# A change to a kernel

A Trainium2 kernel in raw Bass. Each change is traced through the code before it is run; then its result is given, and at the end why.

## The inputs

The reference program's inputs, by name, type and shape:

~~~text
x: float32 [16, 56, 256]
ctx_2048: float32 [16, 1500, 256]
L0_attn_w_qkv: float32 [768, 256]
L0_attn_w_out: float32 [256, 256]
L0_attn_w_c1: float32 [64, 256]
L0_attn_w_c2: float32 [1, 64]
L0_xattn_wq: float32 [256, 256]
L0_xattn_bq: float32 [256]
L0_xattn_wkv: float32 [512, 256]
L0_xattn_bkv: float32 [512]
L0_xattn_wp: float32 [256, 256]
L0_xattn_bp: float32 [256]
L0_ffn_gate_w: float32 [256, 8]
L0_ffn_gate_b: float32 [8]
L0_ffn_w1: float32 [8, 256, 1024]
L0_ffn_b1: float32 [8, 1024]
L0_ffn_w2: float32 [8, 1024, 256]
L0_ffn_b2: float32 [8, 256]
~~~

## The kernel

This version passes the check below. Parts that the changes do not touch are left out, as marked.

~~~python
from contextlib import ExitStack
import math
import numpy as np
import concourse.bass as bass
from concourse import mybir
ALU = mybir.AluOpType
ACT = mybir.ActivationFunctionType
AX = mybir.AxisListType
F32 = mybir.dt.float32
F32R = mybir.dt.float32r
BF16 = mybir.dt.bfloat16
F16 = mybir.dt.float16
U32 = mybir.dt.uint32
I32 = mybir.dt.int32
B, S, D = 16, 56, 256
M = 1500
H, DH = 16, 16
E, F = 8, 1024
P = 128
CH = D // P
SP = 64
TILES = B * SP // P
# ... lines 23 to 26 left out
PAIRS = H // 2
QW = 2 * S
VW = DH + 1
CHUNKS, MC = 3, 500
# ... lines 31 to 33 left out
FT = F // P
A_STEPS = 15
GT = 2 * B * S // P + E - 1
REGION = B * S // P
XT = E * REGION + GT - 2 * B * S // P
DUMP = XT * P
ROUTE = 14
EARLY = 5
XW = D + 4
# ... lines 43 to 45 left out
W_UP = 32.0
# ... lines 47 to 49 left out
BANK_O = 5
BANK_KV = 6
XG_BANK, H_BANK = 0, 1
Y_BANKS = (6, 5)
BANK_A = 7
W_BANKS = ((BANK_S + 1, BANK_S + 2), (BANK_T, BANK_T + 1))
def decoder_layer(nc, x_tok, x_T, ctx_T, w_qkv_T, w_out_T, wq, bq_row, w_kv_T, bk_col, bv_row, wp, bp_row,
                  gate_w, gate_b_row, w1, b1, w2, b2, rope_cos, rope_sin, head_mask, pair_mask, causal, ident, iota_row, sel,
                  before, valid, dump, iota_tiles, out):
    with ExitStack() as ctx:
        def sb(name, shape, dt=F32):
            return ctx.enter_context(nc.sbuf_tensor(name, shape, dt))[:]
        def sem(name):
            return ctx.enter_context(nc.semaphore(name))
        ps = ctx.enter_context(nc.psum_tensor("ps", [P, 8, 512], F32))
        id32 = sb("id32", [P, P])
# ... lines 66 to 73 left out
        before16 = sb("before16", [P, P], BF16)
        ones16 = sb("ones16", [P, P], BF16)
# ... lines 76 to 85 left out
        e_tab = sb("e_tab", [P, GT], I32)
# ... lines 87 to 101 left out
        zeros = sb("zeros", [P, XW])
# ... lines 103 to 118 left out
        g_den = sb("g_den", [P, 4])
        g_rec = sb("g_rec", [P, 4])
        g_gate = sb("g_gate", [P, 4])
        g_spare = sb("g_spare", [P, 4])
        g_token = sb("g_token", [P, 4], U32)
        whole = sb
        attention = ExitStack()
        def sb(name, shape, dt=F32):
            return attention.enter_context(nc.sbuf_tensor(name, shape, dt))[:]
# ... lines 128 to 140 left out
        a_x = sb("a_x", [P, D])
        a_xT = sb("a_xT", [P, CH, P])
# ... lines 143 to 155 stand in the diff
        v_sb = sb("v_sb", [P, 2, M // MT, H, VW])
        cos_sb = sb("cos_sb", [P, DH])
# ... lines 158 to 165 left out
        id_f16 = sb("id_f16", [P, QW], F16)
        nm_row = sb("nm_row", [P, KA + 1], F16)
# ... lines 168 to 210 left out
        w_am = sm[:, 0:CH, 0:2]
        w_s = sm[:, CH:2 * CH, 0:2]
# ... lines 213 to 234 stand in the diff
        dec_in = sem("dec_in")
        small_in = sem("small_in")
# ... lines 237 to 326 left out
        p_dve = sem("p_dve")
        p_pe = sem("p_pe")
# ... lines 329 to 343 stand in the diff
        y_lo_done = sem("y_lo_done")
        row_kept = sem("row_kept")
# ... lines 346 to 348 left out
        spare_zeroed = sem("spare_zeroed")
        scattered = sem("scattered")
        scattered_last = sem("scattered_last")
# ... lines 352 to 358 stand in the diff
        tx_done = sem("tx_done")
        xgT_done = sem("xgT_done")
        m1_done = sem("m1_done")
        b1_out = sem("b1_out")
        gelu_done = sem("gelu_done")
        m2_done = sem("m2_done")
        y_ready = sem("y_ready")
# ... lines 366 to 370 left out
        f_rstd = sem("f_rstd")
        f_out = [sem(f"f_out{q}") for q in range(TILES // 2)]
# ... lines 373 to 378 stand in the diff
        FOR_KV = [(wkv_raw, w_kv_T), (bk_sb[:], bk_col), (bv_b[:], bv_row)]
        FOR_DEC = [(wqkv_sb[:], w_qkv_T), (cos_sb[:], rope_cos), (sin_sb[:], rope_sin), (id32[:], ident),
# ... lines 381 to 386 left out
        W_GRID, W_INT, W_SCALED = (2, 10), (6, 17), 17
        UNIT = ((0, 0), (0, 2), (0, 1), (0, 3), (1, 2), (1, 0), (2, 0), (1, 3), (1, 1), (2, 2), (2, 3), (2, 1))
# ... lines 389 to 394 stand in the diff
            return ps[:, H_BANK + t // 2, D * (t % 2):D * (t % 2) + D]
        def key_place(par, c, g):
            return g if g == 1 else 2 * ((par + c) % 2)
# ... lines 398 to 413 left out
        at = {}
        @block.vector
        def _(dve):
            V = nc.vector
            dve.wait_ge(kv_in, 16 * len(FOR_KV))
            V.tensor_scalar(bk_sb[:], bk_sb[:], W_UP, None, ALU.mult).then_inc(bk_scaled, 1)
            V.tensor_scalar(wkv_hi[:], wkv_raw, W_UP, None, ALU.mult).then_inc(set_dve, 1)
            dve.wait_ge(set_dve, 1)
            V.scalar_tensor_tensor(wkv_lo[:], wkv_raw, W_UP, wkv_hi[:], ALU.mult, ALU.subtract).then_inc(set_dve, 1)
            def weights_grid(n):
# ... lines 424 to 431 left out
                V.tensor_tensor(w_t[n], w_nat[n], rs.unsqueeze(2).to_broadcast(shape), ALU.mult).then_inc(set_dve, 1)
            def weights_int8(n):
# ... lines 434 to 437 left out
                V.tensor_scalar(w_int[n], w_t[n], ROUND + 127.0, ROUND, ALU.min, ALU.subtract).then_inc(set_dve, 1)
                for c in range(CH):
                    V.tensor_scalar(w_diag[n][:, c], id32[:], w_s[:, c, n:n + 1], None, ALU.mult).then_inc(set_dve, 1)
# ... lines 441 to 446 left out
            def unit_step(b, par, u):
                c, g = UNIT[u]
                if g in KEYS:
# ... lines 450 to 452 left out
                    V.scalar_tensor_tensor(k_two[:, i, 1], ps[:, BANK_KV, 0:MC], bk_sb[:, g:g + 1], k_two[:, i, 0],
                                           ALU.add, ALU.subtract).then_inc(unit_out, 1)
# ... lines 455 to 573 left out
            def b_step(k, t):
# ... lines 575 to 661 left out
            def ends_of(counts):
                src = counts
                for i, step in enumerate((1, 2, 4)):
                    own(V.tensor_tensor(scan_e[:, i % 2, 4:], scan_e[:, src, 4:], scan_e[:, src, 4 - step:4 + E - step], ALU.add))
                    settle()
                    src = i % 2
# ... lines 668 to 696 left out
            def late_table():
                late = slice(EARLY, GT)
                few = slice(0, GT - EARLY)
                shape = [P, GT - EARLY, E]
                own(V.tensor_scalar(n_late[:], ps[:, BANK_A, E:2 * E], 1.0 / P, (P - 1.0) / P - 0.5 + 0.5 / P, ALU.mult, ALU.add))
                settle()
                own(V.tensor_scalar(n_late[:], n_late[:], ROUND, ROUND, ALU.add, ALU.subtract))
                settle()
                own(V.tensor_tensor(scan_e[:, 2, 4:], n_late[:], taken[:, 0:E], ALU.subtract))
                own(V.tensor_tensor(shift[:], taken[:, 1:E + 1], taken[:, 0:E], ALU.subtract))
                settle()
                own(V.tensor_tensor(n_late[:], shift[:], scan_e[:, 2, 4:], ALU.subtract))
                ends = ends_of(2)
                own(V.tensor_tensor(e_cmp[:], iota_t[:, few].unsqueeze(2).to_broadcast(shape),
                                    ends.unsqueeze(1).to_broadcast(shape), ALU.is_ge))
                settle()
                own(V.tensor_reduce(e_sum[:, late], e_cmp[:], AX.X, ALU.add))
                own(V.tensor_tensor(e_done[:], e_cmp[:], n_late[:].unsqueeze(1).to_broadcast(shape), ALU.mult))
                settle()
                own(V.tensor_scalar(e_tab[:, late], e_sum[:, late], E - 1.0, None, ALU.min))
                own(V.tensor_reduce(t_done[:, late], e_done[:], AX.X, ALU.add))
                own(V.scalar_tensor_tensor(t_row[:, late], e_sum[:, late], float(REGION), iota_t[:, few], ALU.mult, ALU.add))
                settle()
                own(V.scalar_tensor_tensor(r_tab[:, late], t_row[:, late], taken[:, 0:1], t_done[:, late], ALU.add, ALU.add))
                at["late tiles known"] = n[0]
# ... lines 722 to 767 left out
            V.tensor_tensor(ctx_lo[:, 0], ctx_raw[:, 0], ctx_hi[:, 0], ALU.subtract).then_inc(ctx_lo_done, 1)
# ... lines 769 to 793 left out
            V.tensor_scalar(base8[:], iota8[:], float(REGION * P), None, ALU.mult).then_inc(set_dve, 1)
# ... lines 795 to 806 left out
            for it in range(1, TILES - 1):
                batch(2 * it, 0, it, it + 1, True, it - 1)
                batch(2 * it + 1, 1, it, it + 1, True, it - 1)
            batch(B - 2, 0, TILES - 1, None, True, TILES - 2)
            batch(B - 1, 1, TILES - 1, None, False, TILES - 2)
            def xgT_step(g):
# ... lines 813 to 829 stand in the diff
                V.reciprocal(g_rec[:, one], g_den[:, one]).then_inc(gate_step, 1)
                dve.wait_ge(gate_step, 5 * g + 4)
                V.tensor_tensor(g_gate[:, one], g_num[:, one], g_rec[:, one], ALU.mult).then_inc(gate_step, 1)
            def y_step(g):
                q = g % 4
                e = dve.value_load(e_tab[0:1, g:g + 1], min_val=0, max_val=E - 1)
# ... lines 836 to 849 stand in the diff
            o_step(last)
            xgT_step(1)
# ... lines 852 to 887 stand in the diff
                                    ALU.add, ALU.is_equal).then_inc(hot_made, 1)
            def y_parts(k):
                g = GT - 2 + k
                dve.wait_ge(y_ready, g + 1)
                V.tensor_copy(y_hi[:, k], y_sb[:, g % 2]).then_inc(y_hi_done, 1)
                dve.wait_ge(y_hi_done, k + 1)
                V.tensor_tensor(y_lo[:, k], y_sb[:, g % 2], y_hi[:, k].bitcast(F32), ALU.subtract).then_inc(y_lo_done, 1)
# ... lines 895 to 907 stand in the diff
            h_lo_step(GT - 1, slice(4, FT), 1)
            y_step(GT - 2)
            y_parts(0)
            hot_step(1)
            y_step(GT - 1)
            y_parts(1)
            def normalise(q):
                dve.wait_ge(f_rstd, q + 1)
                for t in (2 * q, 2 * q + 1):
                    V.tensor_scalar(o_all[:, t], last_sum(t), mv8[:, t, 0:1], sm[:, 5, t:t + 1],
                                    ALU.subtract, ALU.mult).then_inc(f_out[q], 1)
            for q in range(TILES // 2):
                two = slice(2 * q, 2 * q + 2)
# ... lines 921 to 934 left out
        def _(sp):
            for dst, src in FOR_KV:
                sp.dma_start(dst, src[:]).then_inc(kv_in, 16)
            def load_x(t, first=False):
                if not first:
                    sp.wait_ge(a_y_done, t)
                sp.dma_start(a_x[:], x_tok[bass.ds(t, 1)].rearrange("a p n -> (a p) n")).then_inc(x_in, 16)
                sp.dma_start(a_xT[:], x_T[bass.ds(t, 1)].rearrange("a p c n -> (a p) c n")).then_inc(x_in, 16)
            def load_ctx(b, j, c, first=False):
                if not first:
                    sp.wait_ge(ctx_lo_done, CHUNKS * b + c - 1)
                sp.dma_start(ctx_raw[:, (CHUNKS * j + c) % 2], ctx_T[bass.ds(b, 1), c].rearrange("a p c n -> (a p) c n")).then_inc(ctx_in[(CHUNKS * j + c) % 2], 16)
# ... lines 947 to 957 left out
            for dst, src in FOR_DEC:
                sp.dma_start(dst, src[:]).then_inc(dec_in, 16)
            for n, src in enumerate((wq, wp)):
                sp.dma_start(w_nat[n], src[:]).then_inc(w_nat_in, 16)
            load_ctx(0, 0, 1, True)
            for dst, src in SMALL:
                sp.dma_start(dst, src[:]).then_inc(small_in, 16)
# ... lines 965 to 967 left out
            sp.dma_start(k_st[KS:KA].rearrange("p a r n -> p (a r) n")[:, 1:, 0:M],
                         k_st[KS:KA, 0, 0:1, 0:M].to_broadcast([KA - KS, 2 * PAIRS - 1, M])).then_inc(ones_in, 16)
# ... lines 970 to 979 left out
            def clear(rows, done, it, q):
                sp.dma_start(rows[bass.ds(it, 1), :, 2 * q:2 * q + 2].rearrange("a p e n -> (a p) e n"),
                             zeros[:].unsqueeze(1).to_broadcast([P, 2, XW])).then_inc(done, 16)
            def keep_x2(t, kept):
                sp.wait_ge(b_x2_kept, kept)
                sp.dma_start(sums_tiles[bass.ds(t, 1)].rearrange("a p n -> (a p) n"),
                             acc[:, bass.ds(t, 1)].rearrange("p a n -> p (a n)")).then_inc(sums_set, 16)
            def two_batches(it, first=False, last=False):
                for j in range(2):
                    b, b_next = 2 * it + 1 + j, 2 * it + 2 + j
                    for u in KEY_UNITS:
                        if u == 8 and j == 1 and not last:
                            load_x(it + 2)
                        keys(b, 1 - j, u)
                        if u == 0 and j == 0 and not first:
# ... lines 995 to 1000 stand in the diff
                            load_ctx(b_next, j, (0, 5, 8).index(u))
            two_batches(0, first=True)
# ... lines 1003 to 1030 stand in the diff
                    sp.wait_ge(row_read, g - 1)
                sp.dma_start(xg[:, g % 2], xs_tiles[rows].rearrange("a p n -> (a p) n")).then_inc(xg_in[g % 2], 16)
            sp.wait_ge(st_done, CHUNKS * PAIRS * (B - 1))
            sp.wait_ge(p_dve, at["early tiles known"])
# ... lines 1035 to 1041 left out
            sp.dma_start(b2_all[:], b2.unsqueeze(0).to_broadcast([P, E, D])).then_inc(b2_in, 16)
            for g in range(2, EARLY):
# ... lines 1044 to 1046 left out
            sp.dma_start(sums_tiles[TILES - 1], acc[:, TILES - 1]).then_inc(sums_last, 16)
            sp.wait_ge(p_dve, at["late tiles known"])
            sp.wait_ge(spare_zeroed, 16)
            sp.wait_ge(scattered_last, 16 * 2)
# ... lines 1051 to 1057 stand in the diff
            for q in range(TILES // 2):
                two = slice(2 * q, 2 * q + 2)
# ... lines 1060 to 1064 left out
        def _(pool):
# ... lines 1066 to 1068 left out
            nc.gpsimd.memset(ones16[:], 1.0).then_inc(set_pool, 1)
            nc.gpsimd.memset(zeros[:], 0.0).then_inc(set_pool, 1)
# ... lines 1071 to 1079 left out
            nc.gpsimd.memset(v_sb[:, 0, :, :, DH:VW], W_UP).then_inc(set_pool, 1)
# ... lines 1081 to 1091 left out
            def kbd_step(t, batches=(0, 1)):
                pool.wait_ge(a_qkT_done, t + 1)
                for g in range(CH):
                    for j in batches:
                        nc.gpsimd.tensor_tensor(
                            a_kbd[:, j, g],
                            a_qkT[:, CH + g, SP * j:SP * j + SP].unsqueeze(1).to_broadcast([P, HG, SP]),
                            hmask[:].unsqueeze(2).to_broadcast([P, HG, SP]), ALU.mult).then_inc(a_kbd_done, 1)
# ... lines 1100 to 1102 left out
            def b_rstd_step(t):
                pool.wait_ge(b_ln, 3 * t + 3)
                nc.gpsimd.tensor_tensor(b_rstd[:], b_ve[:], neg_half[:, 0:1], ALU.pow).then_inc(b_rstd_done, 1)
            def qbd_step(t, j, h, first=False):
                if j == 0:
                    pool.wait_ge(a_qlo_done, 2 * t + h + 1)
                if not first and h == 0:
                    pool.wait_ge(st_done, CHUNKS * PAIRS * (2 * t + j - 1))
                nc.gpsimd.tensor_tensor(
# ... lines 1112 to 1117 stand in the diff
            nc.gpsimd.tensor_copy(id_f16[:], id32[:, 0:QW]).then_inc(set_pool, 1)
            kbd_step(0, (1,))
            pool.wait_ge(small_in, 16 * len(SMALL))
            nc.gpsimd.tensor_copy(before16[:], before32).then_inc(set_pool, 1)
# ... lines 1122 to 1125 left out
            qbd_step(0, 0, 1, True)
            for h in range(2):
# ... lines 1128 to 1133 stand in the diff
                    scatter(it - 2)
                if it > 0:
# ... lines 1136 to 1147 stand in the diff
                for h in range(2):
                    qbd_step(it + 1, 1, h)
            def scatter(t):
                pool.wait_ge(tail_set, 5)
                pool.wait_ge(route, ROUTE * t + 3)
                nc.gpsimd.tensor_tensor(rows_all[:, t, D + 1:D + 2], euler[:], r_gap[:], ALU.pow).then_inc(p_pool, 1)
                pool.wait_ge(xs_zeroed, 16 * 4 * min(t + 1, REGION))
                pool.wait_ge(route, ROUTE * t + 13)
                pool.wait_ge(p_pool, t + 1)
                pool.wait_ge(b_x2_kept, t + 1)
                for k in range(2):
                    nc.gpsimd.indirect_dma_start(
                        out=xs, out_offset=bass.IndirectOffsetOnAxis(ap=slot_scatter[:, t, k:k + 1], axis=0),
                        in_=rows_all[:, t], in_offset=None).then_inc(scattered if t < TILES - 1 else scattered_last, 16)
# ... lines 1162 to 1172 stand in the diff
            ctx_lo_step(B - 1, 1, 1)
            scatter(TILES - 3)
# ... lines 1175 to 1185 stand in the diff
            for q in range(TILES // 2):
                two = slice(2 * q, 2 * q + 2)
# ... lines 1188 to 1190 left out
        def _(act):
            def copy(dst, src):
                return nc.scalar.copy(dst, src)
            def weights_step(n):
                act.wait_ge(set_pe, 2 * n + 2)
                copy((wqqT, wpqT)[n][:], ps[:, W_BANKS[n][0]].bitcast(BF16)[:, 0:CH * D].rearrange("p (c n) -> p c n", c=CH)).then_inc(set_act, 1)
                act.wait_ge(set_pe, 2 * n + 3)
                copy((swq_b, swp_b)[n][:], ps[:, W_BANKS[n][1], 0:D]).then_inc(set_act, 1)
# ... lines 1199 to 1218 left out
            def row_step(b, par, p):
                act.wait_ge(row_done, PAIRS * b + p + 1)
                copy(qbd[KS:KA, par, p].rearrange("p h s -> p (h s)"),
                     ps[KS:KA, BANK_T + CHUNKS * p % 2, TPC * QW:TPC * QW + S].bitcast(F16)).then_inc(row_out, 1)
            def exp_step(b, p, g):
                n = CHUNKS * p + g
                act.wait_ge(st_done, CHUNKS * PAIRS * b + n + 1)
                nc.scalar.activation(pT[0:MT, (PAIRS * b + p) % 3, TPC * g:TPC * g + TPC],
                                     ps[0:MT, BANK_T + n % 2, 0:TPC * QW].rearrange("p (t n) -> p t n", t=TPC),
                                     ACT.Exp, scale=1.0 / W_UP).then_inc(exp_done, 1)
            def oT_step(b, half):
                act.wait_ge(pv_done, PAIRS * b + 4 * half + 4)
                copy(oT_sb[:, b % 2, 4 * half:4 * half + 4], ps[:, BANK_O, 0:4 * QW].rearrange("p (c n) -> p c n", c=4)).then_inc(oT_done, 1)
            def a_step(k, t):
                if k == 1:
                    act.wait_ge(a_v_done, t + 1)
                    for j in range(2):
                        for hp in range(2):
                            src = ps[SP * j:SP * j + SP, BANK_A, 0:D].rearrange("p (r h d) -> p r h d", r=PAIRS, h=2)
                            copy(a_vb[SP * hp:SP * hp + SP, :, j, DH * hp:DH * hp + DH], src[:, :, hp]).then_inc(a_vb_done, 1)
                elif k == 2:
                    act.wait_ge(a_tqk_done, t + 1)
                    copy(a_qkT, ps[:, home(k, t)].rearrange("p (c n) -> p c n", c=4)).then_inc(a_qkT_done, 1)
# ... lines 1242 to 1244 left out
                elif k in (5, 6):
                    act.wait_ge(a_tp_done, 2 * t + k - 4)
                    copy(a_pT[:, 4 * (k - 5):4 * (k - 5) + 4], ps[:, home(k, t)].rearrange("p (c n) -> p c n", c=4)).then_inc(a_pT_done, 1)
                elif k == 8:
                    act.wait_ge(a_to_done, t + 1)
                    copy(a_oT, ps[:, BANK_A, 0:D].rearrange("p (c n) -> p c n", c=CH)).then_inc(a_oT_done, 1)
# ... lines 1251 to 1260 left out
            def b_step(k, t):
                if k == 1:
                    act.wait_ge(b_toq_done, t + 1)
                    copy(b_oqT, ps[:, BANK_A].bitcast(BF16)[:, 0:D].rearrange("p (c n) -> p c n", c=CH)).then_inc(b_oqT_done, 1)
                elif k == 4:
                    act.wait_ge(b_tx2_done, t + 1)
                    copy(b_x2T, ps[:, BANK_A, 0:D].rearrange("p (c n) -> p c n", c=CH)).then_inc(b_x2T_done, 1)
                    copy(acc[:, bass.ds(t, 1)].rearrange("p a n -> p (a n)"), b_x2).then_inc(b_x2_kept, 1)
# ... lines 1269 to 1321 left out
            copy(b1_col[:].rearrange("p e f -> p (e f)"), ps[:, W_BANKS[1][1], D:D + E * FT]).then_inc(b1_out, 1)
# ... lines 1323 to 1333 left out
            nc.scalar.activation(warm[:], b1_col[:, 0, 0:1], ACT.Gelu_apprx_tanh)
            def gelu_half(g, i):
                par = g % 2
                if i == 0:
                    act.wait_ge(p_dve, at["early tiles known"] if g < EARLY else at["late tiles known"])
                e = act.value_load(e_tab[0:1, g:g + 1], min_val=0, max_val=E - 1)
                if g >= 2:
                    act.wait_ge(m2_done, g - 1)
# ... lines 1342 to 1378 stand in the diff
                for t in (2 * q, 2 * q + 1):
                    nc.scalar.activation(o_all[:, t], last_sum(t), ACT.Identity, bias=sm[:, 6, t:t + 1]).then_inc(f_centre, 1)
                for t in (2 * q, 2 * q + 1):
                    act.wait_ge(f_centre, t + 1 - q)
                    nc.scalar.activation(o_all[:, t], o_all[:, t], ACT.Copy, scale=sm[:, 5, t:t + 1]).then_inc(f_out[q], 1)
        @block.tensor
        def _(pe):
            mm = nc.tensor.matmul
            def transpose(dst, src, n):
                return nc.tensor.transpose(dst, src, (id16 if src.dtype == BF16 else id32)[0:n, 0:n])
            def weights_step(n):
# ... lines 1390 to 1402 left out
                mm(ps[:, W_BANKS[n][1], 0:D], ones[:], w_diag[n].rearrange("p c n -> p (c n)"), start=True, stop=True).then_inc(set_pe, 1)
            SPLIT = ((0, 0), (0, 1), (1, 0))
# ... lines 1405 to 1570 left out
            def b_step(k, t, beside=False):
                A = ps[:, BANK_A]
                if k == 1:
                    if beside:
                        pe.wait_ge(a_masked, 2 * t + 6)
                    elif t == TILES - 1:
                        pe.wait_ge(p_dve, at["early tiles known"])
                    pe.wait_ge(b_oq_done, t + 1)
                    for c in range(CH):
                        last = transpose(A.bitcast(BF16)[:, P * c:P * c + P], b_oq[:, P * c:P * c + P], P)
                    last.then_inc(b_toq_done, 1)
                elif k == 2:
                    if beside:
                        pe.wait_ge(a_masked, 2 * t + 6)
                    pe.wait_ge(b_oqT_done, t + 1)
                    for c in range(CH):
                        last = mm(A[:, 0:D], b_oqT[:, c], wpqT[:, c], start=(c == 0), stop=(c == CH - 1))
                    last.then_inc(b_p_done, 1)
                elif k == 4:
                    if beside:
                        pe.wait_ge(a_oT_done, t + 3)
                    pe.wait_ge(b_x2_done, t + 1)
                    for c in range(CH):
                        last = transpose(A[:, P * c:P * c + P], b_x2[:, P * c:P * c + P], P)
                    last.then_inc(b_tx2_done, 1)
                elif k == 5:
                    if beside:
                        pe.wait_ge(a_y_done, t + 3)
                    pe.wait_ge(b_x2T_done, t + 1)
                    for c in range(CH):
                        last = mm(A[:, 0:E], b_x2T[:, c], gw_sb[:, c], start=(c == 0), stop=(c == CH - 1))
                    last.then_inc(b_gate_done, 1)
                elif k == 7:
                    if beside:
                        pe.wait_ge(a_q1_done, t + 3)
                    pe.wait_ge(route, ROUTE * t + 7)
                    last = mm(A[:, 0:E], before16[:], oh16[:], start=True, stop=(t == 0))
                    if t > 0:
                        last = mm(A[:, 0:E], ones16[:], ohsum[:], start=False, stop=True)
                    last.then_inc(p_pe, 1)
# ... lines 1611 to 1615 left out
            def batch(b, j, t_next, units_on, t_before):
                for slot in range(1, PAIRS + 1):
# ... lines 1618 to 1645 left out
                    else:
# ... lines 1647 to 1655 left out
                        if t_next is None and PAIRS * j + slot == 11:
                            mm(ps[:, BANK_KV, 0:E], ones16[:], oh16[:], start=True, stop=False)
                            mm(ps[:, BANK_KV, 0:E], ones16[:], ohsum[:], start=False, stop=True).then_inc(count_early, 1)
# ... lines 1659 to 1681 left out
            for it in range(1, TILES - 1):
                batch(2 * it, 0, it + 1, True, it - 1)
                batch(2 * it + 1, 1, it + 1, True, it - 1)
            batch(B - 2, 0, None, True, TILES - 2)
            batch(B - 1, 1, None, False, TILES - 2)
            def expert_of(g):
                return pe.value_load(e_tab[0:1, g:g + 1], min_val=0, max_val=E - 1)
            def tx(g):
                if g == 0:
# ... lines 1691 to 1743 stand in the diff
            for p in (PAIRS - 2, PAIRS - 1):
                pv(B - 1, 1, p)
# ... lines 1746 to 1788 stand in the diff
                    pe.wait_ge(y_lo_done, k + 1)
                    mm(last_sum(t), token_hot[:, k, t], y_hi[:, k], start=False, stop=False)
# ... lines 1791 to 1796 stand in the diff
            spread(0, 1)
            spread(1, 0)
# ... lines 1799 to 1803 left out
def dump_rows():
    row, tile, choice = np.ogrid[0:P, 0:TILES, 0:2]
    return np.where(row % SP < S, 0, DUMP + (choice * TILES + tile) * P + row).astype(np.float32)
# ... lines 1807 to 1855 left out
~~~

## The check

Each version is built for the chip and then run in the instruction-level simulator with its race detector on. The run must end, and the outputs must be finite and agree with the reference within bounds. A version can fail by a data race, a semaphore race, a deadlock, NaN or inf, wrong values, a read of memory that it has not written, or a refusal by the build. The simulator fills memory that was never written with NaN and refuses most reads of bytes that still belong to an earlier tile.

## Change 1, to the kernel above

~~~diff
--- before.py
+++ after.py
@@ -143,13 +143,11 @@
         a_xqT = sb("a_xqT", [P, CH, P], BF16)
         wkv_hi = sb("wkv_hi", [P, CH, 2 * D], F16)
         wkv_lo = sb("wkv_lo", [P, CH, 2 * D], F16)
-        sb("beside_wkv", [P, CH, D], F32)
-        sb("beside_wkv2", [P, CH, D], F32)
+        w_hl = sb("w_hl", [P, 2, F], F16)
         ctx_raw = sb("ctx_raw", [P, 2, CH, MC])
         ctx_hi = sb("ctx_hi", [P, 2, CH, MC], F16)
-        sb("beside_ctx", [P, CH, MC])
         ctx_lo = sb("ctx_lo", [P, 2, CH, MC], F16)
-        sb("beside_ctx2", [P, CH, MC])
+        w_raw = sb("w_raw", [P, 2, F])
         k_st = sb("k_st", [KA, 2, PAIRS, M + 4], F16)
         k_two = sb("k_two", [P, CH + 1, 2, MC], F16)
         q_st = sb("q_st", [KS, PAIRS, P], F16)
@@ -213,22 +211,23 @@
         w_rs = sm[:, 2 * CH:3 * CH, 0:2]
         attention.close()
         sb = whole
-        w2_sb = sb("w2_sb", [P, E, FT, D])
-        sb("to_keys", [P, 496])
-        w1_sb = sb("w1_sb", [P, 2, CH, F])
+        w2_sb = sb("w2_sb", [P, E, 2, 2 * F], F16)
+        sb("to_keys", [P, 544])
+        w1_sb = sb("w1_sb", [P, 2, CH, 2 * F], F16)
         xg = sb("xg", [P, 2, XW])
-        xgT = sb("xgT", [P, 2, CH, P])
+        xgT_hi = sb("xgT_hi", [P, 2, CH, P], F16)
+        xgT_lo = sb("xgT_lo", [P, 2, CH, P], F16)
         y_sb = sb("y_sb", [P, 2, D])
-        w2_hi = sb("w2_hi", [P, 2, FT, D], F32R)
-        h_hi = sb("h_hi", [P, 2, FT, P], F32R)
-        sb("to_values", [P, 248])
+        to_odd = sb("to_odd", [P, 376])
+        h_hi = sb("h_hi", [P, 2, FT, P], F16)
+        h_lo = sb("h_lo", [P, 2, FT, P], F16)
+        acc_odd = sb("acc_odd", [P, TILES, D])
+        sb("to_values", [P, 1920])
         b2_all = sb("b2_all", [P, E, D])
         hT = sb("hT", [P, 2, FT, P])
         g_b2 = sb("g_b2", [P, 4, D])
         token_row = sb("token_row", [P, P])
         token_hot = sb("token_hot", [P, 2, TILES, P], F32R)
-        w2_lo = sb("w2_lo", [P, 2, FT, D], F32R)
-        h_lo = sb("h_lo", [P, 2, FT, P], F32R)
         y_hi = sb("y_hi", [P, 2, D], F32R)
         y_lo = sb("y_lo", [P, 2, D], F32R)
         kv_in = sem("kv_in")
@@ -329,15 +328,16 @@
         p_pool = sem("p_pool")
         count_early = sem("count_early")
         w2_in = sem("w2_in")
-        w2_ahead = sem("w2_ahead")
         route = sem("route")
         w1_in = [sem(f"w1_in{i}") for i in range(2)]
         xs_zeroed = sem("xs_zeroed")
         sums_set = sem("sums_set")
         sums_last = sem("sums_last")
         row_made = sem("row_made")
-        w2_hi_done = sem("w2_hi_done")
-        w2_lo_done = sem("w2_lo_done")
+        raw_in = [sem(f"raw_in{k}") for k in range(2)]
+        w_parts_made = sem("w_parts_made")
+        w_parts_out = sem("w_parts_out")
+        odd_in = sem("odd_in")
         h_hi_done = sem("h_hi_done")
         h_lo_done = sem("h_lo_done")
         y_hi_done = sem("y_hi_done")
@@ -352,7 +352,7 @@
         xg_in = [sem(f"xg_in{i}") for i in range(2)]
         b1_in = sem("b1_in")
         b2_in = sem("b2_in")
-        added = sem("added")
+        added = [sem(f"added{k}") for k in range(2)]
         gate_step = sem("gate_step")
         gate_done = sem("gate_done")
         row_read = sem("row_read")
@@ -373,6 +373,10 @@
         k_dram = nc.dram_tensor("k_dram", (CH + 1, P, 2, MC), F16).ap()
         xs = nc.dram_tensor("xs", (DUMP + 2 * TILES * P, XW), F32).ap()
         sums = nc.dram_tensor("sums", ((TILES + 1) * P, D), F32).ap()
+        sums_odd = nc.dram_tensor("sums_odd", ((TILES + 1) * P, D), F32).ap()
+        w1_parts = nc.dram_tensor("w1_parts", (E, CH, P, 2 * F), F16).ap()
+        w2_parts = nc.dram_tensor("w2_parts", (E, 2, P, 2 * F), F16).ap()
+        odd_tiles = sums_odd.rearrange("(t p) n -> t p n", p=P)
         sums_tiles = sums.rearrange("(t p) n -> t p n", p=P)
         xs_tiles = xs[0:DUMP].rearrange("(g p) n -> g p n", p=P)
         xs_rows = xs[0:E * REGION * P].rearrange("(e i p) n -> i p e n", e=E, i=REGION)
@@ -389,6 +393,8 @@
         KEY_UNITS = [u for u in range(UNITS) if UNIT[u][1] in KEYS]
         C_FREE = (9 - UNITS, 0, 4)
         W2_AHEAD = (1, 2, 1, 1, 2, 1)
+        PIECES = [(2, e, i) for e in range(E // 2) for i in range(2)] + [(1, e, i) for e in range(E) for i in range(CH)] \
+            + [(2, e, i) for e in range(E // 2, E) for i in range(2)]
         def home(k, t):
             return BANK_S if t == 0 and k in (2, 4, 6) else BANK_A
         def last_sum(t):
@@ -813,17 +819,20 @@
                 dve.wait_ge(tx_done, g + 1)
                 if g < 2:
                     dve.wait_ge(st_done, CHUNKS * PAIRS * (B - 1))
-                V.tensor_copy(xgT[:, g % 2], ps[:, XG_BANK, 0:D].rearrange("p (c n) -> p c n", c=CH)).then_inc(xgT_done, 1)
+                src = ps[:, XG_BANK, 0:D].rearrange("p (c n) -> p c n", c=CH)
+                V.tensor_copy(xgT_hi[:, g % 2], src).then_inc(xgT_done, 1)
+                dve.wait_ge(xgT_done, 2 * g + 1)
+                V.tensor_tensor(xgT_lo[:, g % 2], src, xgT_hi[:, g % 2], ALU.subtract).then_inc(xgT_done, 1)
             def gate(g):
                 row, q = xg[:, g % 2], g % 4
                 one = slice(q, q + 1)
                 if g == EARLY:
                     dve.wait_ge(p_dve, at["late tiles known"])
-                if g > EARLY:
-                    dve.wait_ge(added, 16 * (g - 3))
+                if g >= 4:
+                    dve.wait_ge(added[g % 2], 16 * (g // 2 - 1))
                 V.scalar_tensor_tensor(g_num[:, one], row[:, D + 2:D + 3], e_sum[:, g:g + 1], row[:, D + 1:D + 2],
                                        ALU.is_equal, ALU.max).then_inc(gate_step, 1)
-                V.tensor_scalar(g_den[:, one], row[:, D + 1:D + 2], 1.0, None, ALU.add).then_inc(gate_step, 1)
+                V.tensor_scalar(g_den[:, one], row[:, D + 1:D + 2], 1.0, W_UP, ALU.add, ALU.mult).then_inc(gate_step, 1)
                 V.tensor_scalar(g_spare[:, one], row[:, D:D + 1], 0.5, p_back[:, 2:3], ALU.is_lt, ALU.mult).then_inc(gate_step, 1)
                 dve.wait_ge(gate_step, 5 * g + 3)
                 V.scalar_tensor_tensor(g_token[:, one], row[:, D:D + 1], -1.0, g_spare[:, one], ALU.add, ALU.max).then_inc(row_read, 1)
@@ -836,14 +845,17 @@
                 if g == 0:
                     dve.wait_ge(b2_in, 16)
                 dve.wait_ge(gate_step, 5 * g + 5)
-                V.tensor_scalar(g_b2[:, q], b2_all[:, bass.ds(e, 1)].rearrange("p a n -> p (a n)"), g_gate[:, q:q + 1], None,
-                                ALU.mult).then_inc(gate_done, 1)
+                V.tensor_scalar(g_b2[:, q], b2_all[:, bass.ds(e, 1)].rearrange("p a n -> p (a n)"), g_gate[:, q:q + 1], W_UP,
+                                ALU.mult, ALU.mult).then_inc(gate_done, 1)
                 dve.wait_ge(gate_done, g + 1)
                 dve.wait_ge(m2_done, g + 1)
                 if g > 1:
-                    dve.wait_ge(added, 16 * (g - 1))
+                    dve.wait_ge(added[g % 2], 16 * (g // 2))
                 V.scalar_tensor_tensor(y_sb[:, g % 2], ps[:, Y_BANKS[g % 2], 0:D], g_gate[:, q:q + 1], g_b2[:, q],
                                        ALU.mult, ALU.add).then_inc(y_ready, 1)
+            def h_lo_step(g, fs=slice(0, FT), half=0):
+                dve.wait_ge(h_hi_done, g + 1 + half)
+                V.tensor_tensor(h_lo[:, g % 2, fs], hT[:, g % 2, fs], h_hi[:, g % 2, fs], ALU.subtract).then_inc(h_lo_done, 1)
             last = TILES - 1
             xgT_step(0)
             gate(0)
@@ -852,36 +864,31 @@
             gate(1)
             b_tail(0, last)
             b_tail(1, last)
-            y_step(0)
+            h_lo_step(0)
             b_step(2, last)
             b_tail(2, last)
+            xgT_step(2)
             b_tail(3, last)
-            xgT_step(2)
             gate(2)
-            y_step(1)
+            h_lo_step(1)
+            y_step(0)
             b_step(5, last)
             b_step(6, last)
             dve.wait_ge(p_pe, TILES + 1)
             b_step(7, last)
             xgT_step(3)
+            h_lo_step(2)
+            late_table()
+            y_step(1)
             gate(3)
-            late_table()
-            y_step(2)
             xgT_step(4)
             gate(4)
-            y_step(3)
+            y_step(2)
+            h_lo_step(3)
             xgT_step(EARLY)
             gate(EARLY)
-            y_step(EARLY - 1)
-            def w2_lo_step(g):
-                e = dve.value_load(e_tab[0:1, g:g + 1], min_val=0, max_val=E - 1)
-                dve.wait_ge(w2_hi_done, g - EARLY + 1)
-                V.tensor_tensor(w2_lo[:, g % 2], w2_sb[:, bass.ds(e, 1)].rearrange("p a f n -> p (a f) n"),
-                                w2_hi[:, g % 2].bitcast(F32), ALU.subtract).then_inc(w2_lo_done, 1)
-            def h_lo_step(g, fs=slice(0, FT), half=0):
-                dve.wait_ge(h_hi_done, g - EARLY + 1 + half)
-                V.tensor_tensor(h_lo[:, g % 2, fs], hT[:, g % 2, fs], h_hi[:, g % 2, fs].bitcast(F32),
-                                ALU.subtract).then_inc(h_lo_done, 1)
+            y_step(3)
+            h_lo_step(EARLY - 1)
             def hot_step(k):
                 for t in range(TILES):
                     V.tensor_scalar(token_hot[:, k, t], token_row[:], float(P * t + 1), xg[:, (GT - 2 + k) % 2, D:D + 1],
@@ -895,13 +902,10 @@
             for g in range(EARLY, GT):
                 if g + 1 < GT:
                     xgT_step(g + 1)
-                w2_lo_step(g)
-                if g + 1 < GT:
                     gate(g + 1)
                 if g < GT - 1:
                     h_lo_step(g)
-                    if g > EARLY:
-                        y_step(g - 1)
+                    y_step(g - 1)
             dve.wait_ge(row_kept, 1)
             hot_step(0)
             h_lo_step(GT - 1, slice(0, 4), 0)
@@ -995,6 +999,8 @@
                             sp.wait_ge(xs_zeroed, 16 * 4 * it)
                         if u in (0, 2, 8, 11) and j == 0:
                             clear(xs_rows, xs_zeroed, it, (0, 2, 8, 11).index(u))
+                        if u == 11 and j == 1:
+                            sp.dma_start(odd_tiles[bass.ds(it, 1)].rearrange("a p n -> (a p) n"), zeros[:, 0:D]).then_inc(sums_set, 16)
                         if u == 2 and j == 1 and not first:
                             keep_x2(it - 1, it)
                         if u in (0, 5, 8):
@@ -1003,28 +1009,31 @@
             with sp.Fori(1, TILES - 2) as it:
                 two_batches(it)
             two_batches(TILES - 2, last=True)
-            sp.dma_start(xs_tiles[E * REGION:].rearrange("g p n -> p g n"),
-                         zeros[:].unsqueeze(1).to_broadcast([P, XT - E * REGION, XW])).then_inc(spare_zeroed, 16)
-            sp.dma_start(sums_tiles[TILES], zeros[:, 0:D]).then_inc(sums_set, 16)
-            half = FT // 2
-            ahead = [(e, f) for e in range(E // 2) for f in (0, half)]
+            ahead = [(e, i) for e in range(E // 2) for i in range(2)]
             sp.wait_ge(a_qlo_done, 2 * TILES)
             sp.wait_ge(a_x1_kept, TILES)
             for u, pieces in zip(KEY_UNITS, W2_AHEAD):
                 keys(B - 1, 1, u)
-                for e, f in ahead[:pieces]:
-                    sp.dma_start(w2_sb[:, e, f:f + half], w2[e, :, f:f + half]).then_inc(w2_ahead, 16)
+                sp.wait_ge(w_parts_out, 16 * E)
+                for e, i in ahead[:pieces]:
+                    sp.dma_start(w2_sb[:, e, i], w2_parts[e, i]).then_inc(w2_in, 16)
                 ahead = ahead[pieces:]
             sp.wait_ge(unit_done, UNITS * B)
             sp.wait_ge(ctx_lo_done, CHUNKS * B)
+            sp.wait_ge(w_parts_out, 16 * len(PIECES))
             for e in range(E // 2, E):
-                sp.dma_start(w2_sb[:, e], w2[e]).then_inc(w2_in, 16)
+                sp.dma_start(w2_sb[:, e], w2_parts[e].rearrange("i p n -> p i n")).then_inc(w2_in, 16)
+            sp.dma_start(xs_tiles[E * REGION:].rearrange("g p n -> p g n"),
+                         zeros[:].unsqueeze(1).to_broadcast([P, XT - E * REGION, XW])).then_inc(spare_zeroed, 16)
+            sp.dma_start(sums_tiles[TILES], zeros[:, 0:D]).then_inc(sums_set, 16)
+            for t in (TILES - 1, TILES):
+                sp.dma_start(odd_tiles[t], zeros[:, 0:D]).then_inc(sums_set, 16)
             keep_x2(TILES - 2, TILES - 1)
             def load_w1(g):
                 e = sp.value_load(e_tab[0:1, g:g + 1], min_val=0, max_val=E - 1)
                 if g >= 2:
                     sp.wait_ge(m1_done, 2 * g - 2)
-                sp.dma_start(w1_sb[:, g % 2], w1[bass.ds(e, 1)].rearrange("a p c n -> (a p) c n")).then_inc(w1_in[g % 2], 16)
+                sp.dma_start(w1_sb[:, g % 2], w1_parts[bass.ds(e, 1)].rearrange("a c p n -> p (a c) n")).then_inc(w1_in[g % 2], 16)
             def load_xg(g):
                 rows = bass.ds(sp.value_load(r_tab[0:1, g:g + 1], min_val=0, max_val=XT - 1), 1)
                 if g >= 2:
@@ -1051,7 +1060,9 @@
             for g in range(EARLY, GT):
                 load_xg(g)
                 load_w1(g)
-            sp.wait_ge(added, 16 * (GT - 2))
+            sp.wait_ge(added[1], 16 * ((GT - 2) // 2))
+            sp.dma_start(acc_odd[:], odd_tiles[0:TILES].rearrange("t p n -> p t n")).then_inc(odd_in, 16)
+            sp.wait_ge(added[0], 16 * ((GT - 1) // 2))
             for q in range(TILES // 2):
                 sp.dma_start(acc[:, 2 * q:2 * q + 2], sums_tiles[2 * q:2 * q + 2].rearrange("t p n -> p t n")).then_inc(sum_in[q], 16)
             out_rows = out.rearrange("(t j) p n -> j p t n", j=2)
@@ -1112,6 +1123,29 @@
                     qbd[0:KS, j, 4 * h:4 * h + 4],
                     q_st[:, 4 * h:4 * h + 4, SP * j:SP * j + S].unsqueeze(2).to_broadcast([KS, 4, 2, S]),
                     pmask[:].unsqueeze(1).unsqueeze(3).to_broadcast([KS, 4, 2, S]), ALU.mult).then_inc(qbd_done, 1)
+            def load_piece(n):
+                of, e, i = PIECES[n]
+                src = w1[e, :, i] if of == 1 else w2[e, :, 4 * i:4 * i + 4].rearrange("p f n -> p (f n)")
+                nc.gpsimd.dma_start(w_raw[:, n % 2], src).then_inc(raw_in[n % 2], 16)
+            def split_piece(n):
+                of, e, i = PIECES[n]
+                pool.wait_ge(raw_in[n % 2], 16 * (n // 2 + 1))
+                if n > 0:
+                    pool.wait_ge(w_parts_out, 16 * n)
+                raw = w_raw[:, n % 2]
+                nc.gpsimd.tensor_scalar(raw, raw, W_UP, None, ALU.mult).then_inc(w_parts_made, 1)
+                pool.wait_ge(w_parts_made, 3 * n + 1)
+                nc.gpsimd.tensor_copy(w_hl[:, 0], raw).then_inc(w_parts_made, 1)
+                pool.wait_ge(w_parts_made, 3 * n + 2)
+                nc.gpsimd.tensor_tensor(w_hl[:, 1], raw, w_hl[:, 0], ALU.subtract).then_inc(w_parts_made, 1)
+                pool.wait_ge(w_parts_made, 3 * n + 3)
+                nc.gpsimd.dma_start((w1_parts if of == 1 else w2_parts)[e, i],
+                                    w_hl[:].rearrange("p i n -> p (i n)")).then_inc(w_parts_out, 16)
+                if n + 2 < len(PIECES):
+                    load_piece(n + 2)
+            def split_pieces(it, first, last):
+                for n in range(5 * it + first, min(5 * it + last, len(PIECES))):
+                    split_piece(n)
             ctx_lo_step(0, 0, 1, True)
             pool.wait_ge(dec_in, 16 * len(FOR_DEC))
             nc.gpsimd.tensor_copy(id16[:], id32[:]).then_inc(set_pool, 1)
@@ -1128,6 +1162,8 @@
                 qbd_step(0, 1, h, True)
             pool.wait_ge(set_pe, 5)
             nc.gpsimd.memset(v_sb[:, 1, :, :, DH:VW], W_UP).then_inc(ones_v, 1)
+            load_piece(0)
+            load_piece(1)
             def iteration(it, t_before):
                 ctx_lo_step(2 * it + 1, 1, 1)
                 if it > 1:
@@ -1136,12 +1172,15 @@
                     pool.wait_ge(b_oq_done, it)
                 kbd_step(it + 1)
                 ctx_lo_step(2 * it + 1, 1, 2)
+                split_pieces(it, 0, 2)
                 ctx_lo_step(2 * it + 2, 0, 0)
                 if t_before is not None:
                     b_rstd_step(t_before)
                 ctx_lo_step(2 * it + 2, 0, 1)
+                split_pieces(it, 2, 3)
                 rstd_step(it + 1)
                 ctx_lo_step(2 * it + 2, 0, 2)
+                split_pieces(it, 3, 5)
                 qbd_step(it + 1, 0, 0)
                 ctx_lo_step(2 * it + 3, 1, 0)
                 qbd_step(it + 1, 0, 1)
@@ -1162,11 +1201,11 @@
             def add(g):
                 pool.wait_ge(row_read, g + 1)
                 pool.wait_ge(y_ready, g + 1)
-                if g > 0:
-                    pool.wait_ge(added, 16 * g)
+                if g > 1:
+                    pool.wait_ge(added[g % 2], 16 * (g // 2))
                 nc.gpsimd.indirect_dma_start(
-                    out=sums, out_offset=bass.IndirectOffsetOnAxis(ap=g_token[:, g % 4:g % 4 + 1], axis=0),
-                    in_=y_sb[:, g % 2], in_offset=None, compute_op=ALU.add).then_inc(added, 16)
+                    out=sums_odd if g % 2 else sums, out_offset=bass.IndirectOffsetOnAxis(ap=g_token[:, g % 4:g % 4 + 1], axis=0),
+                    in_=y_sb[:, g % 2], in_offset=None, compute_op=ALU.add).then_inc(added[g % 2], 16)
             iteration(0, None)
             for it in range(1, TILES - 1):
                 iteration(it, it - 1)
@@ -1175,11 +1214,11 @@
             ctx_lo_step(B - 1, 1, 2)
             b_rstd_step(TILES - 2)
             scatter(TILES - 2)
-            pool.wait_ge(sums_set, 16 * TILES)
+            b_rstd_step(TILES - 1)
+            pool.wait_ge(sums_set, 16 * (2 * TILES + 1))
             add(0)
-            b_rstd_step(TILES - 1)
+            scatter(TILES - 1)
             add(1)
-            scatter(TILES - 1)
             pool.wait_ge(sums_last, 16)
             for g in range(2, GT - 2):
                 add(g)
@@ -1342,37 +1381,28 @@
                 act.wait_ge(m1_done, 2 * g + i + 1)
                 for q in range(4):
                     last = nc.scalar.activation(hT[:, par, 4 * i + q], ps[:, H_BANK + 2 * par + i, P * q:P * q + P],
-                                                ACT.Gelu_apprx_tanh,
+                                                ACT.Gelu_apprx_tanh, scale=1.0 / W_UP,
                                                 bias=b1_col[:, bass.ds(e, 1), 4 * i + q:4 * i + q + 1].rearrange("p a n -> p (a n)"))
                 last.then_inc(gelu_done, 1)
-            gelu_half(0, 0)
-            gelu_half(0, 1)
-            b_step(1, TILES - 1)
-            gelu_half(1, 0)
-            gelu_half(1, 1)
-            b_step(4, TILES - 1)
-            def w2_hi_step(g):
-                act.wait_ge(p_dve, at["late tiles known"])
-                e = act.value_load(e_tab[0:1, g:g + 1], min_val=0, max_val=E - 1)
-                act.wait_ge(m2_done, g - 1)
-                copy(w2_hi[:, g % 2], w2_sb[:, bass.ds(e, 1)].rearrange("p a f n -> p (a f) n")).then_inc(w2_hi_done, 1)
             def h_hi_step(g, fs=slice(0, FT), half=1):
                 act.wait_ge(gelu_done, 2 * g + 1 + half)
                 copy(h_hi[:, g % 2, fs], hT[:, g % 2, fs]).then_inc(h_hi_done, 1)
-            for g in range(2, GT):
-                if g >= EARLY:
-                    w2_hi_step(g)
+            for g in range(GT):
                 if g == EARLY:
                     act.wait_ge(row_made, 1)
-                    copy(token_row[:], ps[:, BANK_O, 0:P]).then_inc(row_kept, 1)
+                    copy(token_row[:], ps[:, BANK_A, 0:P]).then_inc(row_kept, 1)
                 gelu_half(g, 0)
                 if g == GT - 1:
                     h_hi_step(g, slice(0, 4), 0)
                 gelu_half(g, 1)
                 if g == GT - 1:
                     h_hi_step(g, slice(4, FT), 1)
-                elif g >= EARLY:
+                else:
                     h_hi_step(g)
+                if g == 0:
+                    b_step(1, TILES - 1)
+                elif g == 1:
+                    b_step(4, TILES - 1)
             for q in (0, 2):
                 act.wait_ge(f_mean, q // 2 + 1)
                 act.wait_ge(f_rstd, q + 1)
@@ -1691,53 +1721,50 @@
                     pe.wait_ge(max_done, PAIRS * B)
                 pe.wait_ge(xg_in[g % 2], 16 * (g // 2 + 1))
                 if g > 0:
-                    pe.wait_ge(xgT_done, g)
+                    pe.wait_ge(xgT_done, 2 * g)
                 for c in range(CH):
                     last = transpose(ps[:, XG_BANK, P * c:P * c + P], xg[:, g % 2, P * c:P * c + P], P)
                 last.then_inc(tx_done, 1)
             def m1_half(g, i):
                 par = g % 2
                 pe.wait_ge(w1_in[par], 16 * (g // 2 + 1))
-                pe.wait_ge(xgT_done, g + 1)
+                pe.wait_ge(xgT_done, 2 * g + 2)
                 if g >= 2:
                     pe.wait_ge(gelu_done, 2 * g - 3 + i)
                 for q in range(4):
                     f = 4 * i + q
-                    for c in range(CH):
-                        last = mm(ps[:, H_BANK + 2 * par + i, P * q:P * q + P],
-                                  w1_sb[:, par, c, P * f:P * f + P], xgT[:, par, c],
-                                  start=(c == 0), stop=(c == CH - 1))
+                    for n, (x, w) in enumerate(SPLIT):
+                        for c in range(CH):
+                            last = mm(ps[:, H_BANK + 2 * par + i, P * q:P * q + P],
+                                      w1_sb[:, par, c, F * w + P * f:F * w + P * f + P], (xgT_hi, xgT_lo)[x][:, par, c],
+                                      start=(n == 0 and c == 0), stop=(n == 2 and c == CH - 1))
                 last.then_inc(m1_done, 1)
             def m1(g):
                 m1_half(g, 0)
                 m1_half(g, 1)
             def m2(g):
+                par = g % 2
                 if g == 0:
-                    pe.wait_ge(w2_ahead, 16 * E)
-                    pe.wait_ge(w2_in, 16 * (E - E // 2))
+                    pe.wait_ge(w2_in, 16 * (E + E // 2))
                 elif g == 1:
                     pe.wait_ge(o_read, TILES)
                 e = expert_of(g)
                 if g >= 2:
                     pe.wait_ge(y_ready, g - 1)
-                for f in range(FT):
-                    if f % 4 == 0:
-                        pe.wait_ge(gelu_done, 2 * g + f // 4 + 1)
-                    last = mm(ps[:, Y_BANKS[g % 2], 0:D], hT[:, g % 2, f],
-                              w2_sb[:, bass.ds(e, 1), f].rearrange("p a n -> p (a n)"), start=(f == 0), stop=(f == FT - 1))
-                last.then_inc(m2_done, 1)
-            def m2_split(g):
-                par = g % 2
-                pe.wait_ge(y_ready, g - 1)
-                pe.wait_ge(w2_lo_done, g - EARLY + 1)
-                pe.wait_ge(h_lo_done, g - EARLY + 1)
+                pe.wait_ge(h_lo_done, g + 1)
                 for f in range(FT):
                     if g == GT - 1 and f == 4:
-                        pe.wait_ge(h_lo_done, g - EARLY + 2)
-                    for i, (x, w) in enumerate(SPLIT):
-                        last = mm(ps[:, Y_BANKS[par], 0:D], (h_hi, h_lo)[x][:, par, f], (w2_hi, w2_lo)[w][:, par, f],
-                                  start=(f == 0 and i == 0), stop=(f == FT - 1 and i == 2))
+                        pe.wait_ge(h_lo_done, g + 2)
+                    for n, (x, w) in enumerate(SPLIT):
+                        a = F * w + D * (f % 4)
+                        last = mm(ps[:, Y_BANKS[par], 0:D], (h_hi, h_lo)[x][:, par, f],
+                                  w2_sb[:, bass.ds(e, 1), f // 4, a:a + D].rearrange("p a n -> p (a n)"),
+                                  start=(f == 0 and n == 0), stop=(f == FT - 1 and n == 2))
                 last.then_inc(m2_done, 1)
+            def carried_odd(q):
+                pe.wait_ge(odd_in, 16)
+                mm(ps[:, H_BANK + q].rearrange("p (t n) -> p t n", t=2), id32[:], acc_odd[:, 2 * q:2 * q + 2],
+                   start=True, stop=False)
             last_tile = TILES - 1
             pe.wait_ge(p_dve, at["early tiles known"])
             tx(0)
@@ -1746,43 +1773,42 @@
             o_back(last_tile)
             m1(0)
             tx(1)
+            m1_half(1, 0)
+            b_step(1, last_tile)
+            m1_half(1, 1)
+            b_step(2, last_tile)
             m2(0)
-            b_step(1, last_tile)
-            m1_half(1, 0)
-            b_step(2, last_tile)
-            m1_half(1, 1)
             tx(2)
+            m1_half(2, 0)
+            b_step(4, last_tile)
+            m1_half(2, 1)
+            b_step(5, last_tile)
             m2(1)
-            b_step(4, last_tile)
-            m1_half(2, 0)
-            b_step(5, last_tile)
-            m1_half(2, 1)
             b_step(7, last_tile)
             mm(ps[:, BANK_A, E:2 * E], ones16[:], oh16[:], start=True, stop=False)
             mm(ps[:, BANK_A, E:2 * E], ones16[:], ohsum[:], start=False, stop=True).then_inc(p_pe, 1)
             tx(3)
+            m1(3)
             m2(2)
-            m1(3)
             tx(4)
+            m1(4)
             m2(3)
-            m1(4)
             pe.wait_ge(p_dve, at["late tiles known"])
             tx(EARLY)
-            m2(EARLY - 1)
-            pe.wait_ge(y_ready, EARLY - 1)
-            mm(ps[:, BANK_O, 0:P], ones16[:], before16[:], start=True, stop=True).then_inc(row_made, 1)
+            mm(ps[:, BANK_A, 0:P], ones16[:], before16[:], start=True, stop=True).then_inc(row_made, 1)
             for g in range(EARLY, GT):
                 m1_half(g, 0)
                 if g + 1 < GT:
                     tx(g + 1)
                 m1_half(g, 1)
-                if g > EARLY:
-                    m2_split(g - 1)
-            m2_split(GT - 1)
+                m2(g - 1)
+            for q in (2, 3):
+                carried_odd(q)
+            m2(GT - 1)
             def carried(q):
                 pe.wait_ge(sum_in[q], 16)
                 mm(ps[:, H_BANK + q].rearrange("p (t n) -> p t n", t=2), id32[:], acc[:, 2 * q:2 * q + 2],
-                   start=True, stop=False)
+                   start=False, stop=False)
             def spread(q, k):
                 for t in (2 * q, 2 * q + 1):
                     pe.wait_ge(hot_made, TILES * k + t + 1)
@@ -1791,6 +1817,8 @@
                     last = mm(last_sum(t), token_hot[:, k, t], y_lo[:, k], start=False, stop=(k == 1 and t % 2 == 1))
                     if k == 1:
                         last.then_inc(hot_done, 1)
+            carried_odd(0)
+            carried_odd(1)
             carried(0)
             spread(0, 0)
             carried(1)
~~~

### Trace

1. The hunks in order.
- Attention buffers: `w_hl` and `w_raw` replace four padding tensors.
- Late buffers: `w2_sb`, `w1_sb` as F16 hi/lo; `xgT_hi/lo`, `to_odd`, F16 `h_hi/h_lo`, `acc_odd`; `w2_lo`, `w2_hi` go.
- Semaphores: `raw_in`, `w_parts_made`, `w_parts_out`, `odd_in`, `added` as two.
- DRAM: `sums_odd`, `w1_parts`, `w2_parts`; a list `PIECES`.
- DVE: two-part `xgT_step`, gate scaled by `W_UP`, `h_lo_step` for every g, a new tail order.
- SP: odd clears, weights from the parts, `acc_odd` load.
- Pool: `split_piece` spread over iterations; `add` by parity; tail reordered.
- ACT: gelu scale, `h_hi_step` for all g, token row from `BANK_A`.
- PE: split m1 and m2, `carried_odd`, new order.

2. Layout. `w_hl` is 2·1024·2 = 4096 B, as were the two `beside_wkv` pads. `w_raw` is 8192 B against 2·4000, so `k_st` moves by +192. `to_keys` grows by 48 floats, also 192, so `w1_sb` still starts with `k_st`, if `w2_sb` starts where attention starts. From there: w1 16384, xg 2080, xgT 2048, y_sb 2048, `to_odd` 1504 gives 24064, exactly half of `k_st` (48128). `h_hi`, `h_lo`, `acc_odd`, `to_values` are 4096+4096+8192+7680 = 24064. Thus `h_hi` and `h_lo` lie in the odd half of `k_st`, and `b2_all` keeps its relative place. Growth is 192 B; the total cannot be formed.

3. Can `h_hi` be written while batch 15 still reads the odd keys? `h_hi_step(0)` waits on `gelu_done`, which follows `m1_done`; `m1(0)` is issued after `pv(B-1, 1, p)` and `o_back`, thus after the last score matmuls. The Trainium skill's TensorE page says matmuls complete in program order. `h_lo` follows `h_hi_done`. Closed.

4. Does w2 land on live bytes? Counting back from `k_st` at 67712: `w_raw` 59520, `ctx_lo` 55520, `ctx_hi` 51520, `ctx_raw` 43520, `w_hl` 39424, `wkv_hi` 35328. The early half ends at 32768, below them all. The late half waits `w_parts_out, 16 * len(PIECES)` besides `ctx_lo_done` and `unit_done`; the last out-DMA follows the last reads of `w_raw`. Closed.

5. The Pool pipeline. PIECES has 8+16+8 = 32 entries; seven iterations of five cover 35, cut by `min`. n=0: `raw_in[0]` 16, then made 1, 2, 3, then out. n=1 waits out 16 before touching `w_hl`. `load_piece(n + 2)` is issued after `3 * n + 3`, so the raw slot has no reader. n=31: raw_in[1] 256, out 496. One out-DMA is in flight at a time, and one raw load per semaphore. SP's 16·8 = 128 names exactly the first eight w2 pieces. `w2_in`: 8 ahead plus 4 makes 192 = 16·(8+4). Pool's operands are all SBUF.

6. Indices. `w_hl` flattens to hi then lo, each F = 1024. m1 reads `F * w + P * f`; m2 reads half `f // 4` at `F * w + D * (f % 4)`, matching `w2[e, :, 4*i:4*i+4]`. `w1[e, :, i]` is one c chunk, and the load puts c in the middle. Scale: m1 is 32 times too large and gelu takes 1/32; `g_gate` carries 1/32, cancelling w2's 32, and `g_b2` multiplies it back. Values agree.

7. `sums_set`. Odd clears: it = 0..6, seven; `keep_x2` for tiles 0..6, seven; `sums_tiles[TILES]` one; odd tiles 7 and 8, two. Total 17 = `2 * TILES + 1`. Every row of `sums_odd` is zeroed before `add(0)`.

8. `added`. Last trips: GT = 21; adds 0..18 give ten even, nine odd; SP waits 16·9 and 16·10. `gate(4)` reuses token slot 0 after `added[0]` 16 (add 0); `gate(5)` after add 1. `y_step(4)` wants 32: adds 0 and 2. `y_step(20)` wants 160, `y_step(19)` 144. Same-parity adds are serial, and the parities hit different DRAM tensors.

9. Could the new tail order deadlock? PE: m1(0), tx1 (xgT 2), m1(1,0), b1, m1(1,1), b2, m2(0). DVE's `h_lo_step(0)` needs only ACT's h_hi(0), which needs m1(0). DVE b2 needs PE b2, which needs ACT b_step(1), placed after h_hi(0). DVE tail 3 plausibly needs `b_rstd_step(7)`; Pool now issues that before `add(0)`, which needs y(0), later on DVE. PE tx2 needs gate(0) through `load_xg`; m1(2,0) needs xgT 6, from `xgT_step(2)` after tail 2. m2(1) needs h_lo(1), after gate(2); y(0) then has m2(0). DVE's wait `p_pe` follows PE b7 after m2(1). `b_tail` is left out, so its own waits are not visible; the printed chain has no cycle.

10. Further trips. m2(2): y_ready 1, h_lo 3. m2(3): y_ready 2, h_lo 4, after y(2) on DVE. Pool's `scatter(7)` needs y(0) first, which precedes DVE b_step(7). load_xg(5) needs row_read 4, gate(3). g=5: m2(4) needs h_lo 5, already before xgT(6). Final: h_hi_done reaches 21 and 22, matching `g + 1 + half` and m2's 21 and 22.

11. Reuse. hT[g%2] is rewritten after `m2_done >= g - 1`, and m2(g-2) already waited for h_lo(g-2), the last hT reader. xgT(g) overwrites g-2's halves after tx(g), issued behind m1(g-2). XG bank: tx(g) waits `2 * g`, both DVE reads. Closed.

12. PSUM. `BANK_A` token row: is the count in columns E:2E still wanted? PE first waits for "late tiles known", which follows DVE's read into `n_late`. m1(1) now runs before m2(0), without its old gelu wait: for banks 3 and 4, the last pv presumably follows the exps (its body is left out).

13. `carried_odd(2)`, `(3)` overwrite banks 3 and 4 while gelu(19) might read. The loop's m2(19) waits h_lo 20, which implies h_hi(19) and gelu(19). Banks 1 and 2 follow m2(20), which waits h_lo 22, so gelu(20) is done. `carried` now has start=False onto bits set by these full-bank matmuls. `odd_in` needs add(17), hence y(17), before m2(20): no cycle.

14. No fault stands. The riskiest access is `h_hi` over the odd key half, closed by `m1(0)` standing behind batch 15's matmuls on PE and by `gelu_done`. The remaining doubt lies in left-out waits of the tail. The forecast is that the version passes.

Verdict before the run: it passes the check (chance of passing: 83 in 100).

### Result

The version passed the check. It also gave the right result on a Trainium2 chip.

## Why change 1 passed

A near version failed with a data race:

~~~text
RaceCondition: Single-core race (core 0)
WRITE(g_token) without proper synchronization with prior op READ(g_token) that updates added0 to 16, but this WRITE only waited on added0 >= 0.
Prior Instruction I-4962 :  PL DMACopy out=[dt.float32@sums_set:[[256, 1152], [1, 256]]] in=[dt.float32@y_sb_set:[[512, 128], [1, 256]], dt.uint32@g_token_set:[[4, 128], [1, 1]], R[Pool_last_index_4960]] queue=qPoolDynamic mode=Copy oob_is_err=True cce_op=AluOpType.add single_packet=False ant_dge_precooked=False  update:S[added0]+=16
[cut]
~~~

From that version to this one:

~~~diff
--- before.py
+++ after.py
@@ -396,6 +396,4 @@
         PIECES = [(2, e, i) for e in range(E // 2) for i in range(2)] + [(1, e, i) for e in range(E) for i in range(CH)] \
             + [(2, e, i) for e in range(E // 2, E) for i in range(2)]
-        def adds_before(g):
-            return (g + 1) // 2 if g % 2 else g // 2
         def home(k, t):
             return BANK_S if t == 0 and k in (2, 4, 6) else BANK_A
@@ -831,5 +829,5 @@
                 if g == EARLY:
                     dve.wait_ge(p_dve, at["late tiles known"])
-                if g > EARLY:
+                if g >= 4:
                     dve.wait_ge(added[g % 2], 16 * (g // 2 - 1))
                 V.scalar_tensor_tensor(g_num[:, one], row[:, D + 2:D + 3], e_sum[:, g:g + 1], row[:, D + 1:D + 2],
@@ -1063,7 +1061,7 @@
                 load_xg(g)
                 load_w1(g)
-            sp.wait_ge(added[1], 16 * adds_before(GT - 2))
+            sp.wait_ge(added[1], 16 * ((GT - 2) // 2))
             sp.dma_start(acc_odd[:], odd_tiles[0:TILES].rearrange("t p n -> p t n")).then_inc(odd_in, 16)
-            sp.wait_ge(added[0], 16 * (GT - 2 - adds_before(GT - 2)))
+            sp.wait_ge(added[0], 16 * ((GT - 1) // 2))
             for q in range(TILES // 2):
                 sp.dma_start(acc[:, 2 * q:2 * q + 2], sums_tiles[2 * q:2 * q + 2].rearrange("t p n -> p t n")).then_inc(sum_in[q], 16)
@@ -1393,5 +1391,5 @@
                 if g == EARLY:
                     act.wait_ge(row_made, 1)
-                    copy(token_row[:], ps[:, XG_BANK, D:D + P]).then_inc(row_kept, 1)
+                    copy(token_row[:], ps[:, BANK_A, 0:P]).then_inc(row_kept, 1)
                 gelu_half(g, 0)
                 if g == GT - 1:
@@ -1790,5 +1788,4 @@
             mm(ps[:, BANK_A, E:2 * E], ones16[:], oh16[:], start=True, stop=False)
             mm(ps[:, BANK_A, E:2 * E], ones16[:], ohsum[:], start=False, stop=True).then_inc(p_pe, 1)
-            mm(ps[:, XG_BANK, D:D + P], ones16[:], before16[:], start=True, stop=True).then_inc(row_made, 1)
             tx(3)
             m1(3)
@@ -1799,4 +1796,5 @@
             pe.wait_ge(p_dve, at["late tiles known"])
             tx(EARLY)
+            mm(ps[:, BANK_A, 0:P], ones16[:], before16[:], start=True, stop=True).then_inc(row_made, 1)
             for g in range(EARLY, GT):
                 m1_half(g, 0)
~~~

The easiest place to break was the reuse of the four `g_token` slots once `added` became one semaphore per parity. `gate(g)` writes slot `g % 4`, which the indirect DMA of `add(g-4)` reads as its offsets. With `if g >= 4:` and `added[g % 2], 16 * (g // 2 - 1)`, `gate(4)` waits `added[0]` 16 (add 0) and `gate(5)` waits `added[1]` 16 (add 1).

The near version had `if g > EARLY:`, so with EARLY = 5 neither `gate(4)` nor `gate(5)` waited on `added`. Its message shows just that: a write of `g_token` against a DMA that reads `g_token` and raises `added0` to 16, where the writer "only waited on added0 >= 0". That is add 0 and, likely, `gate(4)`. The message does not print the writer's id.

In the passing kernel before the change the guard was also `g > EARLY`, but `y_step(2)` stood before `gate(4)` and `y_step(3)` before `gate(EARLY)`: `y_step(2)`, with `16 * (g - 1)`, covered add 0 before `gate(4)`, and `y_step(3)` covered add 1 before `gate(EARLY)`. The new order puts `y_step(1)` before `gate(4)` and `y_step(2)` after it, so that cover is gone. The rule comes from the code and the message.

The trace in hindsight. The forecast was right. Step 8 decided it: it tied `gate(4)` to add 0 and `gate(5)` to add 1, though step 14 named `h_hi` over the odd keys as riskiest.

Its other counts recompute: ten even and nine odd adds, waits 16·9 and 16·10, `sums_set` 17, 32 pieces, `w2_in` 192.

Step 11's "the last hT reader" holds too: `h_lo_step` reads `hT` after `h_hi_step`, and m2 reads only `h_hi` and `h_lo`.

Steps 9 and 12 rest on left-out lines ("plausibly needs", "presumably follows"), and step 4 on an assumed start of `w2_sb`. The pass settles these in the simulator, and the chip run gave the right result.

To carry over. When one completion semaphore is split by parity and the steps around it are reordered, check for each reused slot that its first reuse still waits for the DMA that read it, including reuses once covered by a neighbouring step's wait.
